# Windowed biased attention, layer norms and a top-2 mixture of eight experts

A Trainium2 kernel in raw Bass, and a series of changes to it. Each change is traced through the code, then its result is given.

The attention phase runs 16 steps of 512 tokens, software-pipelined over all engines: `sp` loads `x` and, with some of the stores issued by `act`, moves the fp16 high and low halves of queries and keys through `scratch`. `pe` does the transposes, projections, scores, value products and expert ranks in PSUM; `act` does copies and exponentials, `dve` maxima, residuals and routing, and `pool` splits, bias adds and row scatters. Double buffers are picked by the parity `par`, and most hand-overs between engines go by a counted semaphore whose threshold is computed from the step number. The routed rows are scattered into `slots` in HBM, and a second phase reads them in 71 chunks of 256 rows, runs the expert layers and sums the results into the output.

## The inputs

The reference program's inputs, by name, type and shape:

~~~text
L0_attn_hidden_states: float32 [32, 256, 128]
L0_attn_Wq: float32 [128, 128]
L0_attn_bq: float32 [128]
L0_attn_Wk: float32 [128, 128]
L0_attn_bk: float32 [128]
L0_attn_Wv: float32 [128, 128]
L0_attn_bv: float32 [128]
L0_attn_Wo: float32 [128, 128]
L0_attn_bo: float32 [128]
L0_attn_pos_bias: float32 [16, 64, 64]
L0_ffn_router_w: float32 [8, 128]
L0_ffn_w_gate: float32 [8, 128, 256]
L0_ffn_w_up: float32 [8, 128, 256]
L0_ffn_w_down: float32 [8, 256, 128]
~~~

## The kernel

This version passes the check below. Parts that the changes do not touch are left out, as marked.

~~~python
from contextlib import ExitStack
import math
import concourse.bass as bass
from concourse import mybir
F32 = mybir.dt.float32
F32R = mybir.dt.float32r
F16 = mybir.dt.float16
BF16 = mybir.dt.bfloat16
U32 = mybir.dt.uint32
I32 = mybir.dt.int32
ALU = mybir.AluOpType
ACT = mybir.ActivationFunctionType
AX_X = mybir.AxisListType.X
P = 128
B, S, DM = 32, 256, 128
H, W, STRIDE = 16, 64, 32
D = DM // H
E, HID = 8, 256
WIDE = DM + E
EPS = 1e-5
EULER = 2.718281828459045
SCALE = 1.0 / float(D) ** 0.5
STEPS = B // 2
TOK = 2 * S
TT = TOK // P
CHUNKS = B * S // TOK
HALF = 256
HT = HALF // P
N_TOK = B * S
TOP = 2
ROW = DM + 2
PARTS = N_TOK // HALF
REGION = N_TOK + HALF
FULL = TOP * N_TOK // HALF
SPARE = E - 1
SLOT_CHUNKS = FULL + SPARE
KNOWN = STEPS - 4
FIRST = ((KNOWN + 1) * TOP * TOK - E * (HALF - 1) + HALF - 1) // HALF
REST = SLOT_CHUNKS - FIRST
AHEAD = CHUNKS
XBUF = 8
HBUF = 4
RBUF = 8
WBUF = 3
LATE = 2
G = 4
C = 4
BY_POOL = (4, 7, 10, 13)
UNITS = [(0, 64), (128, 192), (256, 320), (384, 448), (32, 96), (160, 416), (288, 352)]
NU = len(UNITS)
SHARES = [(1.0, 0.5), (0.5, 0.5), (0.5, 1.0 / 3.0), (2.0 / 3.0, 1.0)]
TURNS = NU + 2
# ... lines 53 to 55 left out
def place(j, g):
    return 8 * (j // 2) + 2 * g + j % 2
def build(nc, x, wq, bq, wk, bk, wv, bv, wo, bo, bias, bias_t, rw_t, wg, wu, wd, out):
    scratch = nc.dram_tensor("scratch", (2, 2, 4, C, D * G, TOK), F16, kind="Internal").ap()
    slots = nc.dram_tensor("slots", (E * REGION + SPARE * HALF, ROW), F32, kind="Internal").ap()
    results = nc.dram_tensor("results", (TOP * N_TOK + (E + SPARE) * HALF, DM), F32, kind="Internal").ap()
# ... lines 62 to 64 left out
    with ExitStack() as ctx:
        def sb(name, shape, dt=F32):
            return ctx.enter_context(nc.sbuf_tensor(name, shape, dt))
        def sem(name):
            return ctx.enter_context(nc.semaphore(name))
        both = ctx.enter_context(nc.psum_tensor("both", [P, 2, 512], F32))
        bank = [both[:, i, :] for i in range(2)]
        quarter_ps = both[:, :, :].rearrange("p b (h c) -> p (b h) c", h=2)
        score_ps = ctx.enter_context(nc.psum_tensor("score_ps", [P, 2, 512], F32))
        scoret_ps = ctx.enter_context(nc.psum_tensor("scoret_ps", [P, 2, 512], F32))
        o_ps = ctx.enter_context(nc.psum_tensor("o_ps", [P, 512], F32))
        ctx_ps = ctx.enter_context(nc.psum_tensor("ctx_ps", [P, 512], F32))
# ... lines 77 to 95 left out
        fill_at = sb("fill_at", [P, E], I32)
        result_at = [sb(f"result_at{n}", [P, HT], U32) for n in range(RBUF)]
        expert_at, first_at = sb("expert_at", [P, SLOT_CHUNKS], I32), sb("first_at", [P, SLOT_CHUNKS], I32)
        attention = ExitStack()
        def sb(name, shape, dt=F32):
            return attention.enter_context(nc.sbuf_tensor(name, shape, dt))
        x_sb = sb("x_sb", [P, 2, TT, P])
        xb_sb = sb("xb_sb", [P, 2, TT, P])
        xt_sb = sb("xt_sb", [P, 2, TOK])
        qk_f = sb("qk_f", [P, 2, TOK])
        qk_hl = sb("qk_hl", [P, 2, 2, TOK], F16)
        v_sb = sb("v_sb", [P, 2, NU, H, 2, D + 1])
        neg_max = sb("neg_max", [P, 2, 2, NU, H // 2])
# ... lines 109 to 142 left out
        blocks = products_in.enter_context(nc.sbuf_tensor("blocks", [P, 2, 2, G, 4, TOK], F16))
        stack = products_in.enter_context(nc.sbuf_tensor("stack", [P, 2, 2, G, TOK], F16))
# ... lines 145 to 173 left out
        bias_in = sem("bias_in")
        made = sem("made")
        first_constants = sem("first_constants")
        constants = sem("constants")
        bqs_ready = sem("bqs_ready")
        dve_made = sem("dve_made")
        x_in = sem("x_in")
        xt_ps = sem("xt_ps")
        xt_ready = sem("xt_ready")
        qk_ps, qk_copied = sem("qk_ps"), sem("qk_copied")
        v_ps, v_copied = sem("v_ps"), sem("v_copied")
        halves = sem("halves")
        xb_ready = sem("xb_ready")
        scratched = sem("scratched")
        w_turned = sem("w_turned")
# ... lines 189 to 214 left out
        N_QK, N_CONST = 2, 4
        LINKS = 16
        def after(eng, semaphore, count):
            if not isinstance(count, int) or count > 0:
                eng.wait_ge(semaphore, count)
        def settle(eng):
            eng.nop(nofuse=True)
        def there(k):
            return not isinstance(k, int) or k < STEPS
        def all_steps(eng, step):
            for i in range(STEPS):
                step(i, i % 2, i == 0, i == STEPS - 1)
        def scratch_free(eng, k):
            after(eng, s_stacked, 80 * (k - 1))
            settle(eng)
            after(eng, t_stacked, 80 * (k - 1))
            settle(eng)
        def store_half(eng, k, par, n, copies=range(C)):
            eng.wait_ge(halves, 4 * k + 2 * n + 2)
            eng.nop(nofuse=True)
            for c in copies:
                part = c % 2 if n == 0 else c // 2
                eng.dma_start(scratch[par, n, :, c, :, :].rearrange("j r t -> r j t"),
                              qk_hl[:, n, part, :]).then_inc(scratched, 16)
# ... lines 239 to 241 left out
        def routed(k):
            nc.gpsimd.wait_ge(chain, LINKS * (k + 1))
            settle(nc.gpsimd)
            nc.gpsimd.wait_ge(rows_made, k + 1)
            settle(nc.gpsimd)
        def scatter(k, n):
            nc.gpsimd.indirect_dma_start(slots, bass.IndirectOffsetOnAxis(ap=slot_at[:, k % 2, n:n + 1], axis=0),
                                         rows_sb[:, k % 2, n // TT, n % TT, :], None).then_inc(scattered[k % 2], 16)
        def ranks_ps(k):
            return bank[1 if there(k + 2) else 0][:, HALF:2 * HALF]
        def residual_ps(k):
            if there(k + 1):
                return [(quarter_ps[:, :, 0:WIDE], 0, TT)]
            return [(bank[0][:, 0:3 * WIDE].rearrange("p (t c) -> p t c", c=WIDE), 0, 3),
                    (o_ps[:, HALF:HALF + WIDE].unsqueeze(1), 3, TT)]
# ... lines 257 to 263 left out
        def sb(name, shape, dt=F32):
            return ctx.enter_context(nc.sbuf_tensor(name, shape, dt))
        total_sb = sb("total_sb", [P, 4, TT, DM])
        stats2, mv2 = sb("stats2", [P, 2, TT, 6]), sb("mv2", [P, 4, TT, 2])
        ve2, rstd2, shift2 = sb("ve2", [P, TT]), sb("rstd2", [P, 4, TT]), sb("shift2", [P, 4, TT])
        y_sb = sb("y_sb", [P, 4, TT, DM])
        with nc.Block() as block:
            @block.sync
            def _(sp):
                def load(k, par):
                    after(sp, xt_ps, k)
                    settle(sp)
                    after(sp, xb_ready, k - 1)
                    settle(sp)
                    sp.dma_start(x_sb[:, par, :, :], x_steps[k]).then_inc(x_in, 16)
                load(0, 0)
                for n, src in enumerate((wq, wk)):
                    sp.dma_start(qk_f[:, n, 0:P], src).then_inc(qk_in, 16)
                for dst, src in ((b_q, bq), (b_k, bk)):
                    sp.dma_start(dst[:, :], src.rearrange("(j r a) -> r j a", j=4, a=1),
                                 allow_slow_non_contiguous=True).then_inc(bqk_in, 16)
                for dst, src in ((w_v, wv), (w_o, wo)):
                    sp.dma_start(dst[:, 0:DM], src).then_inc(consts_in, 16)
# ... lines 287 to 290 left out
                for n, src in ((0, bias), (1, bias_t)):
                    for rows in (0, 64):
                        sp.dma_start(prob[rows:rows + 64, n, :], src).then_inc(bias_in, 16)
                def halves_out(k, par):
                    scratch_free(sp, k)
                    store_half(sp, k, par, 0)
                    store_half(sp, k, par, 1, range(2))
                def landed(k):
                    sp.wait_ge(scratched, 16 * 2 * C * (k + 1))
                    settle(sp)
                def stacks(k, par, n, signal, js=range(4)):
                    after(sp, signal, 80 * k)
                    settle(sp)
# ... lines 304 to 310 left out
                def stacks_s(k, par):
                    after(sp, s_ready, NU * (k - 1))
                    settle(sp)
                    stacks(k, par, 0, s_stacked)
                def stacks_t(k, par):
                    after(sp, st_ready, NU * (k - 1))
                    settle(sp)
                    stacks(k, par, 1, t_stacked)
# ... lines 319 to 322 left out
                def rows(k):
                    after(sp, st_ready, NU * k)
                    settle(sp)
                    sp.wait_ge(maxt_ready, k + 1)
                    settle(sp)
                    for a in range(2):
                        sp.dma_start(max_rows[a:a + 65:64, :, :], maxt_sb[:, 64 * a:64 * a + 64]).then_inc(rows_in, 16)
                def step(i, par, first, last):
                    if there(i + 1):
                        stacks_t(i + 1, 1 - par)
                    if there(i + 2):
                        halves_out(i + 2, par)
                    if there(i + 2):
                        landed(i + 2)
                        stacks_s(i + 2, par)
                    if there(i + 3):
                        load(i + 3, 1 - par)
                    if there(i + 1):
                        rows(i + 1)
                load(1, 1)
                store_half(sp, 0, 0, 0)
                landed(0)
                stacks(0, 0, 0, s_stacked, range(2))
                stacks_t(0, 0)
                load(2, 0)
                store_half(sp, 1, 1, 0)
                landed(1)
                stacks_s(1, 1)
                sp.wait_ge(rows_cleared, 1)
                rows(0)
                weights()
# ... lines 354 to 370 left out
                    after(sp, scaled, s + 1 - XBUF)
                    settle(sp)
                    at = table_value(sp, first_at, s, E * REGION + (SPARE - 1) * HALF)
                    sp.dma_start(xin[:, s % XBUF, :, :],
                                 slots[bass.ds(at, HALF), :].rearrange("(p t) c -> p t c", p=P)).then_inc(load_in[s % XBUF], 16)
                sp.wait_ge(st_ready, NU * (STEPS - 1))
                sp.wait_ge(rows_made, KNOWN + 3)
                sp.wait_ge(tables, 1)
                for s in range(SLOT_CHUNKS):
                    if s == FIRST:
                        sp.wait_ge(filled, 16 * (SPARE + E))
                        for n in range(2):
                            sp.wait_ge(scattered[n], 16 * TOP * TT * STEPS // 2)
                        sp.wait_ge(tables, 2)
                    slots_in(s)
# ... lines 386 to 398 left out
            def _(pool):
# ... lines 400 to 415 left out
                link(pool.affine_select(out=windows, in_=windows, compare_op=ALU.not_equal, fill=1.0, base=0,
                                        pattern=[[-1, 2], [0, 64]], channel_multiplier=1))
                pool.affine_select(out=windows, in_=windows, compare_op=ALU.not_equal, fill=1.0, base=-64,
                                   pattern=[[-1, 2], [0, 64]], channel_multiplier=1).then_inc(first_constants, 1)
                pool.wait_ge(first_constants, 1)
                def add_bias(k, par):
                    pool.wait_ge(x_in, 16 * (k + 1))
                    after(pool, res_done, k - 1)
                    settle(pool)
                    pool.tensor_tensor(xb_sb[:, par, :, :], x_sb[:, par, :, :],
                                       b_o[:, :].unsqueeze(1).to_broadcast([P, TT, P]), ALU.add).then_inc(xb_ready, 1)
                def split(k, ns=range(2)):
                    after(pool, scratched, 16 * 2 * C * k)
                    for n in ns:
                        pool.wait_ge(qk_copied, 2 * k + n + 1)
                        settle(pool)
                        pool.tensor_copy(qk_hl[:, n, 0, :], qk_f[:, n, :]).then_inc(halves, 1)
                        pool.wait_ge(halves, 4 * k + 2 * n + 1)
                        pool.tensor_tensor(qk_hl[:, n, 1, :], qk_f[:, n, :], qk_hl[:, n, 0, :], ALU.subtract).then_inc(halves, 1)
                def deviation(k):
                    pool.wait_ge(mv_done, k + 1)
                    settle(pool)
                    pool.tensor_scalar(ve[:, :], mean_var[:, :, 1], EPS, None, ALU.add).then_inc(ve_done, 1)
                    pool.wait_ge(ve_done, k + 1)
                    after(pool, x1_done, k)
                    settle(pool)
                    pool.tensor_tensor(rstd[:, :], ve[:, :], minus_half[:, :], ALU.pow).then_inc(rstd_done, 1)
# ... lines 443 to 446 left out
                def table_constants():
                    pool.wait_ge(halves, 4 * STEPS)
                    settle(pool)
                    pool.iota(region, pattern=[[REGION, E]], base=0, channel_multiplier=0,
                              allow_small_or_imprecise_dtypes=True).then_inc(table_at, 1)
                    pool.iota(marks, pattern=[[0, E], [HALF, PARTS]], base=HALF, channel_multiplier=0,
                              allow_small_or_imprecise_dtypes=True).then_inc(table_at, 1)
                    pool.iota(upto, pattern=[[1, E], [-1, E]], base=0, channel_multiplier=0,
                              allow_small_or_imprecise_dtypes=True).then_inc(table_at, 1)
                    pool.iota(number, pattern=[[1, FIRST], [0, E]], base=0, channel_multiplier=0,
                              allow_small_or_imprecise_dtypes=True).then_inc(table_at, 1)
                def make_fill():
                    pool.wait_ge(st_ready, NU * (STEPS - 1))
# ... lines 460 to 462 left out
                    pool.iota(fill[:, :, :, DM + 1], pattern=[[HALF, E], [1, HT]], base=TOP * N_TOK + E * HALF,
                              channel_multiplier=HT, allow_small_or_imprecise_dtypes=True).then_inc(fill_made, 1)
                def results_out(s):
                    pool.wait_ge(scaled, s + 1)
# ... lines 467 to 473 left out
                def step(i, par, first, last):
                    if last:
                        make_fill()
                    if i >= 3:
                        pool.wait_ge(st_ready, NU * i + 1)
                        settle(pool)
                        scatter(i - 3, NU)
                    if last:
                        deviation(i - 1)
                    if there(i + 2):
                        split(i + 2)
                    if i >= 2:
                        routed(i - 2)
                        behind(i, 1)
                        scatter(i - 2, 0)
                    if there(i + 1):
                        add_bias(i + 1, 1 - par)
                    if not (first or last):
                        deviation(i - 1)
                    if i >= 2:
                        scatter(i - 2, 1)
                        if last:
                            behind(i, 2)
                            scatter(i - 2, 2)
                            scatter(i - 2, 3)
# ... lines 499 to 572 left out
            def _(act):
# ... lines 574 to 577 left out
                def xt_copy(k, par):
                    act.wait_ge(xt_ps, k + 1)
                    after(act, v_ps, k - 1)
                    act.copy(xt_sb[:, par, :], bank[1][:, :]).then_inc(xt_ready, 1)
                def qk_copy(k):
                    for n, (b, s) in enumerate(((b_qs, SCALE), (b_k, 1.0))):
                        act.wait_ge(qk_ps, 2 * k + n + 1)
                        after(act, halves, 4 * k - 2 + 2 * n)
                        act.activation(qk_f[:, n, :], bank[n][:, :], ACT.Identity, bias=b[:, :], scale=s).then_inc(qk_copied, 1)
                def values_of(par, units, quarter, a, src, tiles, rows=32):
                    dst = slice(32 * quarter, 32 * quarter + rows)
                    return act.copy(v_sb[dst, par, units, :, a, 0:D],
                                    quarter_ps[32 * src:32 * src + rows, tiles, 0:P].rearrange("p t (h d) -> p t h d", d=D))
                def v_copy(k, par, part):
                    if part == 0:
                        act.wait_ge(v_ps, k + 1)
                        after(act, pv_done, NU * (k - 1))
                        act.copy(x_logit[:, k % 2, :, :], quarter_ps[:, :, DM:WIDE])
                        for a in range(2):
                            values_of(par, slice(0, TT), 2 * a, a, 2 * a, slice(0, TT), 64)
                    elif part == 1:
                        for quarter in range(2):
                            values_of(par, slice(TT, NU), quarter, 0, quarter + 1, slice(0, 3))
                    else:
                        values_of(par, slice(4, 7, 2), 2, 1, 3, slice(0, 3, 2))
                        values_of(par, slice(4, 7, 2), 3, 1, 0, slice(1, 4, 2))
                        values_of(par, slice(5, 6), 2, 1, 1, slice(3, 4))
                        values_of(par, slice(5, 6), 3, 1, 2, slice(3, 4)).then_inc(v_copied, 1)
                def router_sums():
                    act.wait_ge(r_ps, 1)
# ... lines 608 to 623 left out
                def step(i, par, first, last):
                    if not first:
                        ctx_copy(i - 1)
                    for u in range(NU):
                        act.wait_ge(st_ready, NU * i + u + 1)
                        after(act, pv_done, NU * i + u - 1)
                        act.activation(prob[:, (par + u) % 2, :], turned_scores(i, u)[:, :, :].rearrange("p b c -> p (b c)"),
                                       ACT.Exp).then_inc(exp_done, 1)
                        if u == 0 and first:
                            xt_copy(2, 0)
                        if u == (1 if first else 0) and there(i + 2):
                            qk_copy(i + 2)
                        if 2 <= u < 5 and there(i + 1):
                            v_copy(i + 1, 1 - par, u - 2)
                        if u == 3 and there(i + 2):
                            scratch_free(act, i + 2)
                            store_half(act, i + 2, par, 1, range(2, C))
                        if u in ((2, 3) if last else (5, 6)) and not first:
                            norm(i - 1, (0, 1) if u in (2, 5) else (2, 3))
                        if u == 5 and 4 <= i < 4 + E:
                            weights_high(i - 4)
                        if u == 5 and last:
                            act.wait_ge(w_low, E)
                            act.wait_ge(tables, 1)
# ... lines 648 to 706 left out
                for n in range(RBUF):
                    act.wait_ge(result_out[n], 16 * HT * len(range(n, SLOT_CHUNKS, RBUF)))
                    settle(act)
                for k in range(AHEAD):
# ... lines 711 to 720 left out
            def _(dve):
# ... lines 722 to 724 left out
                clear(0)
                dve.wait_ge(qk_copied, 2)
                dve.wait_ge(halves, 2)
                settle(dve)
# ... lines 729 to 743 left out
                def maximum(k, par, v, ps=score_ps):
                    dve.wait_ge(s_ready, NU * k + v + 1)
                    dve.tensor_reduce(neg_max[:, par, :, v, :], ps[:, :, :].rearrange("p b (h k) -> p b h k", k=W),
                                      AX_X, ALU.max, negate=True).then_inc(max_done, 1)
                def max_copy(k):
                    dve.wait_ge(maxt_ps, k + 1)
                    after(dve, rows_in, 32 * k)
                    dve.tensor_copy(maxt_sb[:, :], bank[0][0:NU * H, 0:P]).then_inc(maxt_ready, 1)
                def normalise(i, par, u):
                    n = NU * i + u
# ... lines 754 to 760 left out
                def residual(k, par):
                    dve.wait_ge(wo_ps, k + 1)
                    dve.wait_ge(xb_ready, k + 1)
                    after(dve, x1_done, k)
                    for ps, t0, t1 in residual_ps(k):
                        dve.tensor_tensor(sum_logit[:, t0:t1, :], ps[:, :, DM:WIDE], x_logit[:, par, t0:t1, :], ALU.add)
                        last = dve.tensor_tensor(res[:, t0:t1, :], ps[:, :, 0:DM], xb_sb[:, par, t0:t1, :], ALU.add)
                    last.then_inc(res_done, 1)
                def deviations(k):
                    dve.wait_ge(res_done, k + 1)
                    for t in range(TT):
                        last = dve.bn_stats(stats[:, t, :], res[:, t, :])
# ... lines 773 to 778 left out
                def shift_x1(k):
                    dve.wait_ge(rstd_done, k + 1)
                    after(dve, x1_done, k)
                    settle(dve)
                    dve.scalar_tensor_tensor(out=shift1[:, :], in0=mean_var[:, :, 0], scalar=-1.0, in1=rstd[:, :],
                                             op0=ALU.mult, op1=ALU.mult).then_inc(shift1_done, 1)
                def second_rows(k):
                    dve.wait_ge(x1_done, k + 1)
                    settle(dve)
                    dve.tensor_copy(rows_sb[:, k % 2, 1, :, 0:DM], rows_sb[:, k % 2, 0, :, 0:DM]).then_inc(rows_made, 1)
                def link(ins, k, n):
                    ins.then_inc(chain, 1)
                    dve.wait_ge(chain, LINKS * k + n)
                    settle(dve)
                def top_a(k):
                    if k == 0:
                        dve.wait_ge(r_ready, 1)
                        settle(dve)
                    dve.tensor_tensor(mean_logit[:, :, :], mean_var[:, :, 0:1].to_broadcast([P, TT, E]),
                                      r_sums[:, 0:1, :].to_broadcast([P, TT, E]), ALU.mult)
                    link(dve.tensor_tensor(sum_logit[:, :, :], sum_logit[:, :, :],
                                           r_sums[:, 1:2, :].to_broadcast([P, TT, E]), ALU.add), k, 1)
                    link(dve.tensor_tensor(logit[:, :, :], sum_logit[:, :, :], mean_logit[:, :, :], ALU.subtract), k, 2)
                    for t in range(TT):
                        last = dve.max(top[:, t, :], logit[:, t, :])
                    link(last, k, 3)
                def top_b(k):
                    dve.scalar_tensor_tensor(out=neg_top[:, :].rearrange("p (t c) -> p t c", t=TT), in0=top[:, :, 0:TOP],
                                             scalar=-1.0, in1=rstd[:, :].unsqueeze(2).to_broadcast([P, TT, TOP]),
                                             op0=ALU.mult, op1=ALU.mult).then_inc(neg_done, 1)
                    for t in range(TT):
                        last = dve.max_index(top_at[:, t, :], top[:, t, :], logit[:, t, :])
                    link(last, k, 4)
                    link(dve.tensor_copy(top_f[:, :, :], top_at[:, :, 0:TOP]), k, 5)
                    for c in range(TOP):
                        last = dve.tensor_tensor(pick[:, c, :, :], lane[:, :].unsqueeze(1).to_broadcast([P, TT, E]),
                                                 top_f[:, :, c:c + 1].to_broadcast([P, TT, E]), ALU.is_equal)
                    link(last, k, 6)
                    link(dve.tensor_tensor(member[:, 0:TT, :], pick[:, 0, :, :], pick[:, 1, :, :], ALU.add), k, 7)
                def gates(k):
                    dve.wait_ge(expo_done, k + 1)
                    settle(dve)
                    link(dve.tensor_scalar(expo1[:, :], expo[:, :], 1.0, None, ALU.add), k, 8)
                    link(dve.reciprocal(gate2[:, :, :].rearrange("p t c -> p (t c)"), expo1[:, :]), k, 9)
                    link(dve.scalar_tensor_tensor(out=gsum[:, :], in0=gate2[:, :, 0], scalar=1e-10, in1=gate2[:, :, 1],
                                                  op0=ALU.add, op1=ALU.add), k, 10)
                    link(dve.reciprocal(ginv[:, :], gsum[:, :]), k, 11)
                    after(dve, scattered[k % 2], 16 * TOP * TT * (k // 2))
                    settle(dve)
                    last = dve.scalar_tensor_tensor(out=rows_sb[:, k % 2, :, :, DM],
                                                    in0=gate2[:, :, :].rearrange("p t c -> p c t"), scalar=float(TOP),
                                                    in1=ginv[:, :].unsqueeze(1).to_broadcast([P, TOP, TT]),
                                                    op0=ALU.mult, op1=ALU.mult)
                    if k >= 2:
                        last = dve.tensor_scalar(rows_sb[:, k % 2, :, :, DM + 1], rows_sb[:, k % 2, :, :, DM + 1],
                                                 float(2 * TOP * TOK), None, ALU.add)
                    link(last, k, 12)
                def places(k, par):
                    dve.wait_ge(rank_ps, k + 1)
                    settle(dve)
                    ranks = ranks_ps(k)[:, 0:(TT + 1) * E].rearrange("p (t e) -> p t e", t=TT + 1)
                    dve.tensor_tensor(slot_of[:, :, :], ranks[:, 0:TT, :],
                                      counts[:, 1 - par, :].unsqueeze(1).to_broadcast([P, TT, E]), ALU.add)
                    link(dve.tensor_tensor(counts[:, par, :], ranks[:, TT, :], counts[:, 1 - par, :], ALU.add), k, 13)
                    for c in range(TOP):
                        last = dve.tensor_tensor(picked[:, c, :, :], pick[:, c, :, :], slot_of[:, :, :], ALU.mult)
                    link(last, k, 14)
                    link(dve.tensor_reduce(slot_f[:, :], picked[:, :, :, :].rearrange("p c t e -> p (c t) e"), AX_X, ALU.add),
                         k, 15)
                    link(dve.tensor_copy(slot_at[:, k % 2, :], slot_f[:, :]), k, 16)
                def step(i, par, first, last):
                    for u in range(TURNS):
# ... lines 851 to 859 left out
                            residual(i - 1, 1 - par)
                            deviations(i - 1)
                        if 1 <= u <= NU:
                            normalise(i, par, u - 1)
                        if u == 6 and 4 <= i < 4 + E:
                            weights_low(i - 4)
                        if u == 6 and i == STEPS - 2:
                            count_known(par)
                        if not (first or last):
                            if u == 1:
                                residual(i - 1, 1 - par)
                            if u == 2:
                                deviations(i - 1)
                            if u == 3:
                                top_a(i - 1)
                            if u == 4:
                                shift_x1(i - 1)
                                top_b(i - 1)
                            if u == 5:
                                gates(i - 1)
                            if u == 6:
                                places(i - 1, 1 - par)
                            if u == 8:
                                second_rows(i - 1)
                        if last:
                            if u == 1:
                                shift_x1(i - 1)
                                place_known_a()
                            if u == 2:
                                place_known_b()
                            if u == 3:
                                top_a(i - 1)
                                top_b(i - 1)
                            if u == 4:
                                gates(i - 1)
                            if u == 5:
                                places(i - 1, 1 - par)
                                second_rows(i - 1)
                def weights_low(e):
                    dve.wait_ge(w_high, e + 1)
                    settle(dve)
                    dve.tensor_tensor(wgu_sb[:, e, 1, :], wgu_sb[:, e, 1, :], wgu_sb[:, e, 0, :],
                                      ALU.subtract).then_inc(w_low, 1)
                done = [0]
                def tied(ins):
                    done[0] += 1
                    ins.then_inc(made_tables, 1)
                    dve.wait_ge(made_tables, done[0])
                def count_known(par):
                    dve.wait_ge(table_at, 4)
                    dve.wait_ge(scratched, 16 * 2 * C * STEPS)
                    dve.wait_ge(v_ps, STEPS - 1)
                    settle(dve)
                    tied(dve.tensor_tensor(taken, counts[:, par, :], region, ALU.subtract))
                    tied(dve.tensor_scalar(at_most, upto, 0.0, None, ALU.is_ge))
                    tied(dve.tensor_tensor(over, taken.unsqueeze(2).to_broadcast([P, E, PARTS]), marks, ALU.is_ge))
                    tied(dve.tensor_reduce(full, over, AX_X, ALU.add))
                    tied(dve.tensor_tensor(summed, at_most, full.unsqueeze(1).to_broadcast([P, E, E]), ALU.mult))
                    tied(dve.tensor_reduce(cum, summed, AX_X, ALU.add))
                    tied(dve.tensor_scalar(jump, full, -float(HALF), float(REGION), ALU.mult, ALU.add))
                def place_known_a():
                    tied(dve.tensor_tensor(past, number, cum.unsqueeze(1).to_broadcast([P, FIRST, E]), ALU.is_ge))
                    tied(dve.tensor_reduce(expert_k, past, AX_X, ALU.add))
                def place_known_b():
                    tied(dve.tensor_copy(expert_at[:, 0:FIRST], expert_k))
                    tied(dve.tensor_tensor(jumps, past, jump.unsqueeze(1).to_broadcast([P, FIRST, E]), ALU.mult))
                    tied(dve.tensor_reduce(first_f, jumps, AX_X, ALU.add))
                    dve.scalar_tensor_tensor(out=first_at[:, 0:FIRST], in0=number[:, :, 0], scalar=float(HALF), in1=first_f,
                                             op0=ALU.mult, op1=ALU.add).then_inc(tables, 1)
# ... lines 929 to 1057 left out
                for k in range(CHUNKS):
                    dve.wait_ge(pool_sums if k in BY_POOL else sum_done, summed_by(k))
                    after(dve, mv2_done, k - 1)
                    for t in range(TT):
# ... lines 1062 to 1080 left out
                                             rstd2[:, k % 4, t:t + 1], ALU.subtract, ALU.mult)
                last.then_inc(last_rows, 1)
            @block.tensor
            def _(pe):
                pe.wait_ge(ident_made, 1)
                def turn_x(k, par):
                    pe.wait_ge(x_in, 16 * (k + 1))
                    if k == 1:
                        pe.wait_ge(qk_copied, 2)
                    elif k >= 2:
                        pe.wait_ge(v_copied, k - 1)
                        after(pe, chain, LINKS * (k - 4) + 13)
                    for t in range(TT):
                        last = pe.transpose(bank[1][:, t * P:(t + 1) * P], x_sb[:, par, t, :], ident[:, :])
                    last.then_inc(xt_ps, 1)
                def project_qk(k, par):
                    after(pe, maxt_ready, k - 1)
                    pe.wait_ge(xt_ready, k + 1)
                    if k == 1:
                        pe.wait_ge(qk_copied, 2)
                    for n, w in enumerate((w_q, w_k)):
                        if k == 0:
                            pe.wait_ge(w_turned, n + 1)
                        pe.matmul(bank[n][:, :], w[:, :], xt_sb[:, par, :], start=True, stop=True).then_inc(qk_ps, 1)
                def router_products():
                    pe.wait_ge(rw_in, 32)
                    pe.wait_ge(wo_turned, 1)
                    pe.wait_ge(sums_made, 2)
                    for n, part in enumerate((0, 2, 1)):
                        last = pe.matmul(o_ps[:, n * E:(n + 1) * E], ctxt_sb[:, part * P:(part + 1) * P], w_v[:, DM:WIDE],
                                         start=True, stop=True)
                    last.then_inc(r_ps, 1)
                def ranks(k):
                    pe.wait_ge(chain, LINKS * k + 7)
                    pe.wait_ge(res_done, k + 1)
                    if there(k + 2):
                        pe.wait_ge(v_copied, k + 3)
                    width = (TT + 1) * E
                    m = member[:, :, :].rearrange("p t e -> p (t e)")
                    pe.matmul(ranks_ps(k)[:, 0:width], tri[:, :], m, start=True, stop=False, skip_group_check=True)
                    for b in range(1, TT + 1):
                        last = pe.matmul(ranks_ps(k)[:, b * E:width], ones[:, :], m[:, 0:width - b * E],
                                         start=False, stop=True, skip_group_check=True)
                    last.then_inc(rank_ps, 1)
                def project_v(k, par):
                    if k >= 2:
                        pe.wait_ge(res_done, k - 1)
                    else:
                        pe.wait_ge(qk_copied, 2 * (k + 2))
                    for t in range(TT):
                        last = pe.matmul(quarter_ps[:, t, 0:WIDE], xt_sb[:, par, t * P:(t + 1) * P], w_v[:, :],
                                         start=True, stop=True)
                    last.then_inc(v_ps, 1)
                def products(ps, par, u, a_of, b_of):
# ... lines 1135 to 1171 left out
                def values(i, par, u):
                    n = NU * i + u
                    pe.wait_ge(exp_done, n + 1)
                    if u == 0:
                        pe.wait_ge(v_copied, i + 1)
                    after(pe, norm_done, n)
                    if u < 3:
                        for pair in range(H // 2):
                            cols = slice(18 * pair, 18 * pair + 18)
                            for quarter in range(4):
                                rows = slice(32 * quarter, 32 * quarter + 32)
                                h, q0 = 2 * pair + quarter // 2, 32 * (quarter % 2)
                                last = pe.matmul(o_ps[rows, cols], prob[:, (par + u) % 2, h * W + q0:h * W + q0 + 32],
                                                 v_sb[:, par, u, h, :, :].rearrange("p a d -> p (a d)"), start=True, stop=True)
                    else:
                        for h in range(H):
                            rows = slice(64 * (h % 2), 64 * (h % 2) + 64)
                            cols = slice(18 * (h // 2), 18 * (h // 2) + 18)
                            last = pe.matmul(o_ps[rows, cols], prob[:, (par + u) % 2, h * W:(h + 1) * W],
                                             v_sb[:, par, u, h, :, :].rearrange("p a d -> p (a d)"), start=True, stop=True)
                    last.then_inc(pv_done, 1)
# ... lines 1193 to 1206 left out
                def project_out(k):
                    pe.wait_ge(ctxt_ready, k + 1)
                    if there(k + 1):
                        pe.wait_ge(maxt_ready, k + 2)
                    after(pe, chain, LINKS * (k - 1) + 13)
                    if there(k + 3):
                        pe.wait_ge(qk_copied, 2 * (k + 4))
                    if k == 0:
                        pe.wait_ge(r_ready, 1)
                    for ps, t0, t1 in residual_ps(k):
                        for t in range(t0, t1):
                            last = pe.matmul(ps[:, t - t0, :], ctxt_sb[:, t * P:(t + 1) * P], w_o[:, :], start=True, stop=True)
                    last.then_inc(wo_ps, 1)
                def turn_maxima(k, par):
                    pe.wait_ge(max_done, NU * (k + 1))
                    pe.wait_ge(v_copied, k + 1)
                    pe.transpose(bank[0][0:NU * H, 0:P], neg_max[:, par, :, :, :].rearrange("p n u h -> p (n u h)"),
                                 ident[:, :]).then_inc(maxt_ps, 1)
                def step(i, par, first, last):
                    for u in range(TURNS):
                        if u < NU:
# ... lines 1228 to 1233 left out
                            if there(i + 1) and v < NU:
                                scores(i + 1, 1 - par, v)
                        if u == (NU if first else NU - 1) and there(i + 1):
                            turn_maxima(i + 1, 1 - par)
                        if u == 0:
                            if first:
                                turn_x(2, 0)
                            elif last:
                                project_out(i - 1)
                            elif there(i + 2):
                                project_qk(i + 2, par)
                        if u == NU and there(i + 2):
                            bias_s(i + 2, 0)
                        if u == NU and there(i + 2):
                            scores(i + 2, par, 0)
                        if u == NU + 1:
                            if there(i + 1):
# ... lines 1251 to 1253 left out
                        if u == NU and last:
                            turn(0)
                        if first and u == 2:
                            pe.wait_ge(constants, 1)
                        if u >= 2:
                            context(i, par, u - 2)
                        if last and u == 5:
                            ranks(i - 1)
                        if 1 <= u <= NU:
                            values(i, par, u - 1)
                        if u == 1 and first:
                            project_qk(2, 0)
                        if u == 1 and not (first or last):
                            project_out(i - 1)
                        if u == 2 and there(i + 1):
                            project_v(i + 1, 1 - par)
                        if u == 5 and not (first or last):
                            ranks(i - 1)
                def turn(s):
                    pe.wait_ge(load_in[s % XBUF], 16 * (s // XBUF + 1))
                    if s == 0:
                        pe.wait_ge(res_done, STEPS - 1)
                    if s < 2 * HT * HBUF:
                        after(pe, x_low, s)
                    elif s == 2 * HT * HBUF:
                        pe.wait_ge(chain, LINKS * (STEPS - 1) + 13)
                    else:
                        pe.wait_ge(x_low, s - 1)
# ... lines 1282 to 1297 left out
                def down(s, e):
                    pe.wait_ge(h_done, s + 1)
                    after(pe, scaled, s - 1)
                    if s == 0:
                        pe.wait_ge(res_done, STEPS)
                    y = (o_ps, ctx_ps)[s % 2]
                    for t in range(HT):
# ... lines 1305 to 1315 left out
                project_v(0, 0)
                pe.transpose(o_ps[:, HALF:HALF + P], w_o[:, 0:DM], ident[:, :]).then_inc(wo_ps1, 1)
                pe.wait_ge(dve_made, 2)
                for v in range(NU):
# ... lines 1320 to 1341 left out
def kernel(**inputs):
# ... lines 1343 to 1363 left out
    for name, v in arrays.items():
        v = np.ascontiguousarray(v)
        feeds[f"in_{name}"] = v
        args.append(nc.dram_tensor(f"in_{name}", v.shape, mb.dt.from_np(v.dtype), kind="ExternalInput").ap())
    args.append(nc.dram_tensor("out_0", (B, S, DM), mb.dt.float32, kind="ExternalOutput").ap())
# ... lines 1369 to 1372 left out
~~~

## The check

Each version is built for the chip and then run in the instruction-level simulator with its race detector on. The run must end, and the outputs must be finite and agree with the reference within bounds. A version can fail by a data race (a PSUM bank conflict among them), a semaphore race, a deadlock, NaN or inf, wrong values, a read of memory that it has not written, or a refusal by the build. The simulator fills memory that was never written with NaN and refuses most reads of bytes that still belong to an earlier tile.

## Change 1, to the kernel above

~~~diff
--- before.py
+++ after.py
@@ -39,6 +39,7 @@
 REST = SLOT_CHUNKS - FIRST
 AHEAD = CHUNKS
 XBUF = 8
+XDEEP = 3
 HBUF = 4
 RBUF = 8
 WBUF = 3
@@ -99,7 +100,7 @@
         attention = ExitStack()
         def sb(name, shape, dt=F32):
             return attention.enter_context(nc.sbuf_tensor(name, shape, dt))
-        x_sb = sb("x_sb", [P, 2, TT, P])
+        x_sb = sb("x_sb", [P, XDEEP, TT, P])
         xb_sb = sb("xb_sb", [P, 2, TT, P])
         xt_sb = sb("xt_sb", [P, 2, TOK])
         qk_f = sb("qk_f", [P, 2, TOK])
@@ -177,7 +178,7 @@
         constants = sem("constants")
         bqs_ready = sem("bqs_ready")
         dve_made = sem("dve_made")
-        x_in = sem("x_in")
+        x_in = [sem(f"x_in{n}") for n in range(XDEEP)]
         xt_ps = sem("xt_ps")
         xt_ready = sem("xt_ready")
         qk_ps, qk_copied = sem("qk_ps"), sem("qk_copied")
@@ -270,13 +271,13 @@
         with nc.Block() as block:
             @block.sync
             def _(sp):
-                def load(k, par):
-                    after(sp, xt_ps, k)
+                def load(k):
+                    after(sp, xt_ps, k + 1 - XDEEP)
                     settle(sp)
-                    after(sp, xb_ready, k - 1)
+                    after(sp, xb_ready, k + 1 - XDEEP)
                     settle(sp)
-                    sp.dma_start(x_sb[:, par, :, :], x_steps[k]).then_inc(x_in, 16)
-                load(0, 0)
+                    sp.dma_start(x_sb[:, k % XDEEP, :, :], x_steps[k]).then_inc(x_in[k % XDEEP], 16)
+                load(0)
                 for n, src in enumerate((wq, wk)):
                     sp.dma_start(qk_f[:, n, 0:P], src).then_inc(qk_in, 16)
                 for dst, src in ((b_q, bq), (b_k, bk)):
@@ -294,7 +295,7 @@
                 def halves_out(k, par):
                     scratch_free(sp, k)
                     store_half(sp, k, par, 0)
-                    store_half(sp, k, par, 1, range(2))
+                    store_half(sp, k, par, 1)
                 def landed(k):
                     sp.wait_ge(scratched, 16 * 2 * C * (k + 1))
                     settle(sp)
@@ -328,6 +329,8 @@
                     for a in range(2):
                         sp.dma_start(max_rows[a:a + 65:64, :, :], maxt_sb[:, 64 * a:64 * a + 64]).then_inc(rows_in, 16)
                 def step(i, par, first, last):
+                    if there(i + 3):
+                        load(i + 3)
                     if there(i + 1):
                         stacks_t(i + 1, 1 - par)
                     if there(i + 2):
@@ -335,16 +338,14 @@
                     if there(i + 2):
                         landed(i + 2)
                         stacks_s(i + 2, par)
-                    if there(i + 3):
-                        load(i + 3, 1 - par)
                     if there(i + 1):
                         rows(i + 1)
-                load(1, 1)
+                load(1)
                 store_half(sp, 0, 0, 0)
                 landed(0)
                 stacks(0, 0, 0, s_stacked, range(2))
                 stacks_t(0, 0)
-                load(2, 0)
+                load(2)
                 store_half(sp, 1, 1, 0)
                 landed(1)
                 stacks_s(1, 1)
@@ -419,10 +420,10 @@
                                    pattern=[[-1, 2], [0, 64]], channel_multiplier=1).then_inc(first_constants, 1)
                 pool.wait_ge(first_constants, 1)
                 def add_bias(k, par):
-                    pool.wait_ge(x_in, 16 * (k + 1))
+                    pool.wait_ge(x_in[k % XDEEP], 16 * (k // XDEEP + 1))
                     after(pool, res_done, k - 1)
                     settle(pool)
-                    pool.tensor_tensor(xb_sb[:, par, :, :], x_sb[:, par, :, :],
+                    pool.tensor_tensor(xb_sb[:, par, :, :], x_sb[:, k % XDEEP, :, :],
                                        b_o[:, :].unsqueeze(1).to_broadcast([P, TT, P]), ALU.add).then_inc(xb_ready, 1)
                 def split(k, ns=range(2)):
                     after(pool, scratched, 16 * 2 * C * k)
@@ -478,7 +479,7 @@
                         pool.wait_ge(st_ready, NU * i + 1)
                         settle(pool)
                         scatter(i - 3, NU)
-                    if last:
+                    if not first:
                         deviation(i - 1)
                     if there(i + 2):
                         split(i + 2)
@@ -488,8 +489,6 @@
                         scatter(i - 2, 0)
                     if there(i + 1):
                         add_bias(i + 1, 1 - par)
-                    if not (first or last):
-                        deviation(i - 1)
                     if i >= 2:
                         scatter(i - 2, 1)
                         if last:
@@ -631,13 +630,10 @@
                                        ACT.Exp).then_inc(exp_done, 1)
                         if u == 0 and first:
                             xt_copy(2, 0)
-                        if u == (1 if first else 0) and there(i + 2):
+                        if u == 1 and there(i + 2):
                             qk_copy(i + 2)
                         if 2 <= u < 5 and there(i + 1):
                             v_copy(i + 1, 1 - par, u - 2)
-                        if u == 3 and there(i + 2):
-                            scratch_free(act, i + 2)
-                            store_half(act, i + 2, par, 1, range(2, C))
                         if u in ((2, 3) if last else (5, 6)) and not first:
                             norm(i - 1, (0, 1) if u in (2, 5) else (2, 3))
                         if u == 5 and 4 <= i < 4 + E:
@@ -1084,14 +1080,14 @@
             def _(pe):
                 pe.wait_ge(ident_made, 1)
                 def turn_x(k, par):
-                    pe.wait_ge(x_in, 16 * (k + 1))
+                    pe.wait_ge(x_in[k % XDEEP], 16 * (k // XDEEP + 1))
                     if k == 1:
                         pe.wait_ge(qk_copied, 2)
                     elif k >= 2:
                         pe.wait_ge(v_copied, k - 1)
                         after(pe, chain, LINKS * (k - 4) + 13)
                     for t in range(TT):
-                        last = pe.transpose(bank[1][:, t * P:(t + 1) * P], x_sb[:, par, t, :], ident[:, :])
+                        last = pe.transpose(bank[1][:, t * P:(t + 1) * P], x_sb[:, k % XDEEP, t, :], ident[:, :])
                     last.then_inc(xt_ps, 1)
                 def project_qk(k, par):
                     after(pe, maxt_ready, k - 1)
~~~

This change gives `x_sb` three slots with one `x_in` semaphore each, issues loads earlier, stores all of half 1 from `sp` in `halves_out`, and moves `deviation` and `qk_copy`. Two things are to be checked: whether `load(k)` waits until `turn_x` and `add_bias` have read its slot, and whether `deviation(i - 1)` ahead of `split(i + 2)` on `pool` leaves no cycle of waits.

`load(k)` writes slot `k % XDEEP`, last filled by `load(k - 3)`. That slot is read by `turn_x(k - 3)` and `add_bias(k - 3)`, which raise `xt_ps` and `xb_ready` by one each. `load(k)` waits for both at `k + 1 - XDEEP`, or k - 2, which counts steps 0 to k - 3. Loads 0, 1 and 2 wait for nothing and take three different slots. Readers wait for `16 * (k // XDEEP + 1)` on the slot's own counter, and `load(k + 3)` cannot raise it before both have passed. The slot is protected.

In step i, `deviation(i - 1)` waits for the moments of `res`, so `residual(i - 1)` must run, and that waits for `wo_ps` at i. `project_out(i - 1)` waits for `qk_copied` at 2(i + 3), while `project_qk(i + 2)` stands one turn ahead of it on `pe`. `qk_copy(i + 2)` waits for `halves` at 4i + 6 and 4i + 8. Each split adds four, so `split(i + 1)`, one `pool` step earlier, completes 4i + 8. This chain never asks for `split(i + 2)`, and no circle closes.

Verdict: it passes the check.

Result: the version passed the check.

## Change 2, on top of change 1

This one passes the check and is taken as given; later changes start from it.

~~~diff
--- before.py
+++ after.py
@@ -295,7 +295,7 @@
                 def halves_out(k, par):
                     scratch_free(sp, k)
                     store_half(sp, k, par, 0)
-                    store_half(sp, k, par, 1)
+                    store_half(sp, k, par, 1, range(2))
                 def landed(k):
                     sp.wait_ge(scratched, 16 * 2 * C * (k + 1))
                     settle(sp)
@@ -479,7 +479,7 @@
                         pool.wait_ge(st_ready, NU * i + 1)
                         settle(pool)
                         scatter(i - 3, NU)
-                    if not first:
+                    if last:
                         deviation(i - 1)
                     if there(i + 2):
                         split(i + 2)
@@ -489,6 +489,8 @@
                         scatter(i - 2, 0)
                     if there(i + 1):
                         add_bias(i + 1, 1 - par)
+                    if not (first or last):
+                        deviation(i - 1)
                     if i >= 2:
                         scatter(i - 2, 1)
                         if last:
@@ -630,8 +632,11 @@
                                        ACT.Exp).then_inc(exp_done, 1)
                         if u == 0 and first:
                             xt_copy(2, 0)
-                        if u == 1 and there(i + 2):
+                        if u == (1 if first else 0) and there(i + 2):
                             qk_copy(i + 2)
+                        if u == (3 if first else 2) and there(i + 2):
+                            scratch_free(act, i + 2)
+                            store_half(act, i + 2, par, 1, range(2, C))
                         if 2 <= u < 5 and there(i + 1):
                             v_copy(i + 1, 1 - par, u - 2)
                         if u in ((2, 3) if last else (5, 6)) and not first:
~~~

## Change 3, on top of change 2

~~~diff
--- before.py
+++ after.py
@@ -295,7 +295,7 @@
                 def halves_out(k, par):
                     scratch_free(sp, k)
                     store_half(sp, k, par, 0)
-                    store_half(sp, k, par, 1, range(2))
+                    store_half(sp, k, par, 1)
                 def landed(k):
                     sp.wait_ge(scratched, 16 * 2 * C * (k + 1))
                     settle(sp)
@@ -634,9 +634,6 @@
                             xt_copy(2, 0)
                         if u == (1 if first else 0) and there(i + 2):
                             qk_copy(i + 2)
-                        if u == (3 if first else 2) and there(i + 2):
-                            scratch_free(act, i + 2)
-                            store_half(act, i + 2, par, 1, range(2, C))
                         if 2 <= u < 5 and there(i + 1):
                             v_copy(i + 1, 1 - par, u - 2)
                         if u in ((2, 3) if last else (5, 6)) and not first:
@@ -1090,15 +1087,13 @@
                         pe.wait_ge(qk_copied, 2)
                     elif k >= 2:
                         pe.wait_ge(v_copied, k - 1)
-                        after(pe, chain, LINKS * (k - 4) + 13)
                     for t in range(TT):
-                        last = pe.transpose(bank[1][:, t * P:(t + 1) * P], x_sb[:, k % XDEEP, t, :], ident[:, :])
+                        last = pe.transpose(bank[1][:, t * P:(t + 1) * P], x_sb[:, par, t, :], ident[:, :])
                     last.then_inc(xt_ps, 1)
                 def project_qk(k, par):
                     after(pe, maxt_ready, k - 1)
+                    after(pe, res_done, k - 2)
                     pe.wait_ge(xt_ready, k + 1)
-                    if k == 1:
-                        pe.wait_ge(qk_copied, 2)
                     for n, w in enumerate((w_q, w_k)):
                         if k == 0:
                             pe.wait_ge(w_turned, n + 1)
@@ -1115,12 +1110,12 @@
                     pe.wait_ge(chain, LINKS * k + 7)
                     pe.wait_ge(res_done, k + 1)
                     if there(k + 2):
-                        pe.wait_ge(v_copied, k + 3)
+                        pe.wait_ge(maxt_ready, k + 3)
                     width = (TT + 1) * E
                     m = member[:, :, :].rearrange("p t e -> p (t e)")
-                    pe.matmul(ranks_ps(k)[:, 0:width], tri[:, :], m, start=True, stop=False, skip_group_check=True)
+                    pe.matmul(bank[0][:, 256:256 + width], tri[:, :], m, start=True, stop=False, skip_group_check=True)
                     for b in range(1, TT + 1):
-                        last = pe.matmul(ranks_ps(k)[:, b * E:width], ones[:, :], m[:, 0:width - b * E],
+                        last = pe.matmul(bank[0][:, 256 + b * E:256 + width], ones[:, :], m[:, 0:width - b * E],
                                          start=False, stop=True, skip_group_check=True)
                     last.then_inc(rank_ps, 1)
                 def project_v(k, par):
~~~

This change has `sp` store all of half 1 in `halves_out`, indexes `x_sb` by `par` in `turn_x`, puts `ranks` in `bank[0]`, and alters several waits on `pe`. Two things are to be checked: whether `turn_x(k, par)` reads the `x_sb` slot that `load(k)` filled, and whether `ranks` writes the columns that `places` reads through `ranks_ps(k)`.

`load(2)` fills slot `2 % XDEEP`, slot 2, and raises `x_in[2]`. At turn 0 of step 0, `turn_x(2, 0)` waits for `x_in[2]` at 16 but reads `x_sb[:, par, t, :]` with `par` 0, slot 0. That slot belongs to `load(0)` and then to `load(3)`, which `sp` issues at the head of step 0 once `xt_ps` and `xb_ready` stand at 1. `turn_x(2, 0)` supplies only the third `xt_ps`, so it does not hold back `load(3)`. `pe` has waited for `x_in[0]` at 16, in `turn_x(0, 0)`, while `load(3)` takes it to 32. The DMA write and the transpose race on slot 0, and step 2's tokens are not transposed.

`ranks(k)` writes 40 columns of `bank[0]` from 256. `places` reads `ranks_ps(k)`, which is in `bank[1]` for k up to 13, so routing would read the wrong bank.

A circle stands ahead of that: in step 1, `project_qk(3, par)` waits for `res_done` at 1, from `residual(0)`, which needs `project_out(0)`, a turn later on `pe`. Both faults lie in step 1, behind the race of step 0.

Verdict: it fails with a data race.

Result: the version failed with a data race.

~~~text
RaceCondition: Single-core race (core 0)
READ(x_sb) without proper synchronization with prior op WRITE(x_sb) that updates x_in0 to 32, but this READ only waited on x_in0 >= 16. The prior op is SDMA packets on HWDGE queue of SP (qSPDynamicHW) engines 0,1,2,3,4,5,6,7,8,9,10,11,12,13,14,15 (#43 on engine 0).
Prior Instruction I-129 :  SP DMACopy out=[dt.float32@x_sb_set:[[1536, 128], [128, 4], [1, 128]]] in=[dt.float32@in_x_set+196608:[[128, 128], [16384, 4], [1, 128]]] queue=qSPDynamicHW mode=Copy oob_is_err=True cce_op=AluOpType.bypass single_packet=False ant_dge_precooked=True  update:S[x_in0]+=16
[cut]
~~~

## Change 4, on top of change 2

~~~diff
--- before.py
+++ after.py
@@ -295,7 +295,7 @@
                 def halves_out(k, par):
                     scratch_free(sp, k)
                     store_half(sp, k, par, 0)
-                    store_half(sp, k, par, 1, range(2))
+                    store_half(sp, k, par, 1)
                 def landed(k):
                     sp.wait_ge(scratched, 16 * 2 * C * (k + 1))
                     settle(sp)
@@ -634,9 +634,6 @@
                             xt_copy(2, 0)
                         if u == (1 if first else 0) and there(i + 2):
                             qk_copy(i + 2)
-                        if u == (3 if first else 2) and there(i + 2):
-                            scratch_free(act, i + 2)
-                            store_half(act, i + 2, par, 1, range(2, C))
                         if 2 <= u < 5 and there(i + 1):
                             v_copy(i + 1, 1 - par, u - 2)
                         if u in ((2, 3) if last else (5, 6)) and not first:
~~~

This change has `sp` store all four copies of half 1 in `halves_out` and removes the `act` stores for those steps. Two things are to be checked: whether `scratched` still rises by `16 * 2 * C` per step, as `landed` and `split` expect, and whether `scratch_free` on `sp` alone protects every copy in `scratch` from being overwritten before it is read.

`halves_out(k, par)` issues `store_half(sp, k, par, 0)` and `store_half(sp, k, par, 1)`, each with the default `range(C)`, four copies. Eight DMAs of 16 give 128, equal to `16 * 2 * C`; before, `sp` issued six of them and `act` two. `landed(k)` waits for 128(k + 1), and `sp` reaches the stores of step k + 1 only behind it. `split(k + 1)` waits for the same 128(k + 1) before it overwrites `qk_hl`. The wait for `halves` at 4k + 4 already stood on `sp`, so no engine gains a wait.

`scratch` has two slots, chosen by `par`, so step k reuses the slot of step k - 2. The copies out of it are counted in `s_stacked` and `t_stacked`, 80 per step each. `scratch_free(sp, k)` waits for both at 80(k - 1), the counts of steps 0 to k - 2. It stands first in `halves_out`. The Trainium skill's page "DMA: Bandwidth & Descriptors" places a semaphore wait on the issuing sequencer, before dispatch, so all eight stores follow those reads, including copies 2 and 3 of half 1.

Verdict: it passes the check.

Result: the version passed the check.
